# A change to a kernel

A Trainium2 kernel in raw Bass. Each change is traced through the code before it is run; then its result is given, and at the end why.

## The kernel

This version passes the check below. Parts that the changes do not touch are left out, as marked.

~~~python
from contextlib import ExitStack
import numpy as np
import concourse.bass as bass
from concourse import mybir
F32 = mybir.dt.float32
F32R = mybir.dt.float32r
I32 = mybir.dt.int32
U32 = mybir.dt.uint32
ALU = mybir.AluOpType
ACT = mybir.ActivationFunctionType
AXX = mybir.AxisListType.X
P = 128
B, L, D = 8, 512, 256
TT = L // P
DC = D // P
UC = 3 * DC
NF = L // 2 // P
HF = 64
E, TOPK, HID = 16, 4, 128
PARTS = TOPK + 1
# ... lines 21 to 77 left out
def after(eng, sem, value):
    if not isinstance(value, int) or value > 0:
        eng.wait_ge(sem, value)
# ... lines 81 to 84 left out
def build(nc, io, out):
    ctx = ExitStack()
    with ctx:
        def sb(name, shape, dt=F32):
            return ctx.enter_context(nc.sbuf_tensor(name, shape, dt))
        def sem(name):
            return ctx.enter_context(nc.semaphore(name))
        rows_d = nc.dram_tensor("expert_rows", [NROWS, ROW], F32, kind="Internal").ap()
        parts_d = nc.dram_tensor("token_parts", [NTOK * PARTS + NPAD, D], F32, kind="Internal").ap()
# ... lines 94 to 99 left out
        chan = sb("chan", [P, 5 * UC + DC])
        fpar = sb("fpar", [HF, 4])
        bout = sb("bout", [P, D])
        ident = sb("ident", [P, P])
# ... lines 104 to 107 left out
        dest = sb("dest", [P, TT * TOPK], I32)
        tile_at = sb("tile_at", [P, 3])
        b_in = chan[:, 0:UC]
        s_b = chan[:, 4 * UC:5 * UC]
        f_bias = chan[:, 5 * UC:5 * UC + DC]
        def tap(j, m):
            return chan[:, (1 + j) * UC + m:(1 + j) * UC + m + 1]
        xtok = sb("xtok", [P, TT, D])
        r = sb("r", [P, TT, D])
        stats = sb("stats", [P, TT, 6])
        var = sb("var", [P, TT])
        mdiff = sb("mdiff", [P, TT])
        msum = sb("msum", [P, TT])
# ... lines 121 to 127 stand in the diff
        lmax = sb("lmax", [P, TT])
        lg = sb("lg", [P, TT, E])
        ex = sb("ex", [P, TT, E])
        m8 = sb("m8", [P, TT, 8])
        i8 = sb("i8", [P, TT, 8], U32)
        den = sb("den", [P, TT])
        rden = sb("rden", [P, TT])
        onehot = sb("onehot", [P, TT, TOPK, E])
        maskp = sb("maskp", [P, 2 * TT + 1, E])
        base = sb("base", [P, E])
        slot_e = sb("slot_e", [P, TT, E])
        slot_f = sb("slot_f", [P, TT * TOPK])
        slot = [sb(f"slot{q}", [P, TT * TOPK], U32) for q in range(2)]
# ... lines 141 to 154 left out
        cnt_i = sb("cnt_i", [P, E], I32)
        ntl_i = sb("ntl_i", [P, E], I32)
# ... lines 157 to 166 left out
        with ExitStack() as half:
            def ab_(name, shape, dt=F32):
                return half.enter_context(nc.sbuf_tensor(name, shape, dt))
            def as_read(name, shape):
                with nc.sbuf_tensor(name, shape, F32) as place:
# ... lines 172 to 204 left out
        ob = [ob0[:, :, :], xtok[:, :, :]]
        more_parts = sb("more_parts", [P, PARTS * D])[:, :]
        yb = [early[:, t * PARTS * D:(t + 1) * PARTS * D] for t in range(TT - 1)] + [more_parts]
        s1 = [r, acc]
        bank = [ctx.enter_context(nc.psum_tensor(f"bank{q}", [P, 512], F32)) for q in range(8)]
        ld_net, ld_decay, ld_ident, ld_win, ld_chan, ld_fwd, ld_inv, ld_out, ld_ffn, ld_moe, ld_route, ld_dump = (
            sem(n) for n in ("ld_net", "ld_decay", "ld_ident", "ld_win", "ld_chan", "ld_fwd", "ld_inv", "ld_out",
                             "ld_ffn", "ld_moe", "ld_route", "ld_dump"))
        ld_xT, ld_xhi, pool_xlo = sem("ld_xT"), sem("ld_xhi"), sem("pool_xlo")
        ld_whi, win_lo = sem("ld_whi"), sem("win_lo")
        ld_xtok = sem("ld_xtok")
        ln_bn, ln_mv, ln_var, ln_sd, ln_rstd, ln_nmr = (
            sem(n) for n in ("ln_bn", "ln_mv", "ln_var", "ln_sd", "ln_rstd", "ln_nmr"))
        k_mm, k_arg, k_sin, k_filt, k_fwd, k_even, k_sum, zeroed = (
            sem(n) for n in ("k_mm", "k_arg", "k_sin", "k_filt", "k_fwd", "k_even", "k_sum", "zeroed"))
        pe_u, pe_fwd, pe_y, pe_x1T, pe_gate, pe_h, pe_zT, pe_o, pe_sh, pe_rank = (
            sem(n) for n in ("pe_u", "pe_fwd", "pe_y", "pe_x1T", "pe_gate", "pe_h", "pe_zT", "pe_o",
                             "pe_sh", "pe_rank"))
        act_u, act_s, act_even, act_x1T, act_exp, act_silu, act_zT, act_x1, act_row = (
            sem(n) for n in ("act_u", "act_s", "act_even", "act_x1T", "act_exp", "act_silu", "act_zT", "act_x1", "act_row"))
        dve_V, dve_mul, dve_prod, dve_Y, dve_conv, dve_z, dve_y, dve_lg, dve_aT, dve_top, dve_r, dve_acc, dve_slot, dve_row = (
            sem(n) for n in ("dve_V", "dve_mul", "dve_prod", "dve_Y", "dve_conv", "dve_z", "dve_y", "dve_lg", "dve_aT", "dve_top",
                             "dve_r", "dve_acc", "dve_slot", "dve_row"))
        pool_xb, pool_conv, pool_seen, dve_seen = (sem(n) for n in ("pool_xb", "pool_conv", "pool_seen", "dve_seen"))
        act_tap = sem("act_tap")
        scattered = sem("scattered")
        stored = [sem(f"stored{q}") for q in range(2)]
        tabled, padded, tab_made, tab_ready = sem("tabled"), sem("padded"), sem("tab_made"), sem("tab_ready")
        ld_xt = [sem(f"ld_xt{q}") for q in range(RING)]
        t_xT, t_h, t_aT, t_y = (sem(n) for n in ("t_xT", "t_h", "t_aT", "t_y"))
        t_xhi, t_xlo, t_sl, t_a, t_ahi, t_alo, t_yc = (
            sem(n) for n in ("t_xhi", "t_xlo", "t_sl", "t_a", "t_ahi", "t_alo", "t_yc"))
        ld_w13 = [sem(f"ld_w13_{n}") for n in range(NPART)]
# ... lines 238 to 247 stand in the diff
        SUMS = ((2, 3), (7, 6))
        SPREAD = E // (UNROLL // 2)
        LATE = 2
        LAST_B = NTURN - NTURN0 - 1
        block = ctx.enter_context(nc.Block())
        def batches(eng, body, first=3, end=B - 1):
            for i in range(first):
                body(i, i % 2, i // 2)
            with eng.Fori((first + 1) // 2, (end + 1) // 2) as h:
                body(2 * h - 1, 1, h - 1)
                body(2 * h, 0, h)
            for i in range(end, B + 1):
# ... lines 260 to 265 stand in the diff
            return isinstance(i, int) and i == 0
        def is1(i):
            return isinstance(i, int) and i == 1
        def has_next(i):
            return not (isinstance(i, int) and i >= B - 1)
        def two_next(i):
            return not (isinstance(i, int) and i >= B - 2)
        def is_end(i):
            return isinstance(i, int) and i == B - 1
        def has_this(i):
            return not (isinstance(i, int) and i == B)
        def tiles(eng, turn, first, between=None, last=None):
            def group(g, q, h, *b):
                for j in range(PAIRS):
                    turn(g, j, q, h)
                    if b:
                        last(*b, 2 * j)
                        last(*b, 2 * j + 1)
            for g in range(first):
                group(g, g % 2, g // 2)
                if between:
                    between(g)
            with eng.Fori(first // 2, (NTURN0 if last else NTURN) // 2) as h:
                group(2 * h, 0, h)
                group(2 * h + 1, 1, h)
            if last:
                half = NTURN0 // 2
                group(NTURN0, 0, half)
                group(NTURN0 + 1, 1, half, 0, 0, 0)
                with eng.Fori(1, (NTURN - NTURN0) // 2) as h:
                    group(2 * h + NTURN0, 0, h + half, 2 * h - 1, 1, h - 1)
                    group(2 * h + NTURN0 + 1, 1, h + half, 2 * h, 0, h)
            for j in range(AT_Y):
                turn(NTURN, j, 0, NTURN // 2)
            if last:
                for b in range(LAST_B, B + 1):
                    for u in range(UNROLL):
                        last(b, b % 2, b // 2, u)
# ... lines 304 to 312 left out
        def _(sp):
            for dst, name in ((pe, "c_pe"), (fw1, "W1"), (fpar[:, :], "fpar"), (fw2, "W2")):
                sp.dma_start(dst, io[name]).then_inc(ld_net, 16)
# ... lines 316 to 326 left out
            for dst, name in ((tri, "c_tri"), (eidx, "c_eidx"), (base0, "c_base"), (dest, "c_dest"), (tile_at, "c_tile")):
                sp.dma_start(dst[:, :], io[name]).then_inc(ld_route, 16)
            def load_xT(i):
                sp.wait_ge(pe_u, UC * i)
# ... lines 331 to 343 left out
            def body(i, q, h):
# ... lines 345 to 351 left out
                if isinstance(i, int) and i == GROUP_B[0] + 1:
                    sp.wait_ge(dve_conv, 2 * VC * B)
                    sp.wait_ge(pool_conv, 2 * DC * B)
                    sp.wait_ge(pe_u, UC * B)
# ... lines 356 to 377 left out
            first_row, pad_at, calls = [], [], []
            def turn(g, j, q, h):
# ... lines 380 to 398 left out
            def last(b, q, h, u):
                if isinstance(b, int) and u == 0:
                    if b == 0:
                        sp.wait_ge(stored[0], 16 * (B // 2))
                        sp.wait_ge(stored[1], 16 * (B // 2))
                    for n in range(UNROLL):
                        if b == 0:
                            sp.wait_ge(res_out[n], 16 * NTURN0)
                        if b == GROUP_B[0]:
                            sp.wait_ge(res_out[n], 16 * NTURN)
                if u % 2 == 0 and has_this(b):
                    t = u // 2
                    if not is0(b):
                        sp.wait_ge(ln_bn, TT * (B + b - 1) + t + 1)
                    sp.dma_start(yb[t],
                                 parts_d[bass.ds((b * L + t * P) * PARTS, P * PARTS), :].rearrange("(p k) d -> p (k d)", k=PARTS)
                                 ).then_inc(ld_last[t], 16)
            tiles(sp, turn, 8, lambda g: g == 2 and table_row(1), last)
            sp.wait_ge(f_ob, TT - TT // 2)
            sp.dma_start(out[B - 1, L // 2:, :].rearrange("(t p) d -> p t d", p=P), ob[(B - 1) % 2][:, TT // 2:, :]
                         ).then_inc(end_stored, 16)
            for q in range(2):
                sp.wait_ge(stored[q], 16 * B)
            sp.wait_ge(end_stored, 16)
        @block.gpsimd
        def _(pool):
# ... lines 425 to 432 left out
            def add_bias(i):
                pool.wait_ge(ld_xtok, 16 * (i + 1))
                nc.gpsimd.tensor_tensor(out=xtok[:, :, :], in0=xtok[:, :, :],
                                        in1=bout[:, :].unsqueeze(1).broadcast_to([P, TT, D]),
                                        op=ALU.add).then_inc(pool_xb, 1)
            def conv_x0(i, q):
                for c in range(DC):
                    dst = x0[q][:, c, :]
                    pool.wait_ge(act_tap, 2 * DC * i + DC + c + 1)
                    nc.gpsimd.tensor_tensor(out=dst, in0=dst, in1=prodA[:, c, :], op=ALU.add).then_inc(pool_conv, 1)
                    pool.wait_ge(pool_conv, 2 * (DC * i + c) + 1)
                    nc.gpsimd.tensor_tensor(out=dst, in0=dst, in1=up[VC + c][:, 2:], op=ALU.add).then_inc(pool_conv, 1)
# ... lines 445 to 452 left out
            def body(i, q, h):
# ... lines 454 to 466 left out
                if not is0(i):
                    pool.wait_ge(dve_slot, SLOT_N * i)
                    if has_this(i):
# ... lines 470 to 472 left out
                        for n in range(TT * TOPK):
# ... lines 474 to 476 left out
            def scatter(n, q):
                pool.indirect_dma_start(
                    out=rows_d, out_offset=bass.IndirectOffsetOnAxis(ap=slot[q][:, n:n + 1], axis=0),
                    in_=row[:, n // TOPK, n % TOPK, :], in_offset=None).then_inc(scattered, 16)
            batches(pool, body, 1, B - 3)
            def turn(g, j, q, h):
                pair = back(g, j, q, h, AT_Y)
                if pair:
# ... lines 485 to 487 left out
                    for u in (2 * v, 2 * v + 1):
                        pool.indirect_dma_start(
                            out=parts_d,
                            out_offset=bass.IndirectOffsetOnAxis(ap=xt[:, q_ * UNROLL + u, D + 1:D + 2].bitcast(U32), axis=0),
                            in_=ty[:, u, :], in_offset=None
                        ).then_inc(res_out[u], 16)
                if isinstance(g, int) and 2 <= g < 2 + TT * TOPK // LATE and j % (PAIRS // LATE) == 0:
                    if g == 2 and j == 0:
                        pool.wait_ge(act_row, TT * B)
# ... lines 497 to 503 stand in the diff
            def forward(f, src, done, i=0):
                for s in range(2):
                    if f == 1 and s == 1:
                        after(pe_e, dve_slot, SLOT_N * (i - 1))
                    ps = bank[SUMS[f][s]]
                    for part in range(2):
                        for t in range(2):
                            mm = te_.matmul(ps[:, part * D:(part + 1) * D],
                                            fwd[:, 2 * s + t, part * NF * P + f * P:part * NF * P + (f + 1) * P],
                                            src[:, 2 * s + t, :], start=(t == 0), stop=(t == 1))
                    mm.then_inc(done, 1)
            def project_u(i, pieces=range(UC)):
                for n in pieces:
# ... lines 517 to 519 left out
                    if n >= 2:
                        pe_e.wait_ge(act_u, UC * i + n - 1)
                    else:
                        after(pe_e, dve_acc, 2 * (i - 2))
                        after(pe_e, act_u, UC * (i - 1) + UC - 1 + n)
                    for c in range(DC):
                        for part, (w, x) in enumerate(((w_in_hi, xT_hi), (w_in_lo, xT_hi), (w_in_hi, xT_lo))):
                            mm = te_.matmul(bank[n % 2][:, :], w[:, c, m * P:(m + 1) * P], x[:, c, :],
                                            start=(c == 0 and part == 0), stop=(c == DC - 1 and part == 2))
                    mm.then_inc(pe_u, 1)
            def transpose_z(i):
# ... lines 531 to 534 left out
                for t in range(TT):
                    at = t // 2 + (t % 2) * 2 * P
                    for c in range(DC):
                        mm = te_.transpose(bank[6 + t // 2][:, (t % 2) * D + c * P:(t % 2) * D + (c + 1) * P],
                                           vc[:, c, at:at + 2 * P - 1:2], ident[:, :])
                    if t % 2:
                        mm.then_inc(pe_zT, 1)
            def project_out(i):
                pe_e.wait_ge(dve_y, DC * (i + 1))
                for t in range(TT):
                    for c in range(DC):
                        mm = te_.matmul(bank[4 + t // 2][:, (t % 2) * D:(t % 2 + 1) * D],
                                        yx[:, c, t * P:(t + 1) * P], w_out[:, c, :],
                                        start=(c == 0), stop=(c == DC - 1))
                    if t % 2:
                        mm.then_inc(pe_o, 1)
            pe_e.wait_ge(ld_net, 16 * 4)
            te_.matmul(bank[4][0:HF, :], fw1, pe, start=True, stop=True).then_inc(k_mm, 1)
# ... lines 553 to 555 left out
            te_.matmul(bank[5][0:HF, :], fw2, h1T, start=True, stop=True).then_inc(k_mm, 1)
            project_u(0, range(3, UC))
            pe_e.wait_ge(k_sin, 2)
            pe_e.wait_ge(zeroed, ZEROED)
            pe_e.wait_ge(ld_decay, 32)
            for t in range(TT):
                at = t // 2 + (t % 2) * 2 * P
                mm = te_.matmul(bank[2 + t // 2][:, (t % 2) * D:(t % 2 + 1) * D], h2T[:, at:at + 2 * P - 1:2],
                                fw3, start=True, stop=True)
                if t % 2:
                    mm.then_inc(k_mm, 1)
# ... lines 567 to 577 left out
            def body(i, q, h):
# ... lines 579 to 587 left out
                if not is0(i):
                    pe_e.wait_ge(act_x1, TT * i)
# ... lines 590 to 593 left out
                    for c in range(DC):
                        for t in range(TT):
                            mm = te_.transpose(bank[6 + c][:, t * P:(t + 1) * P],
                                               x1[1 - q][:, t, c * P:(c + 1) * P], ident[:, :])
                        mm.then_inc(pe_x1T, 1)
                if has_this(i):
                    after(pe_e, dve_r, 2 * i)
                    for f in range(NF):
                        pe_e.wait_ge(dve_Y, 2 * (NF * i + f + 1))
                        for c in range(DC):
                            for s in range(2):
                                for part in range(2):
                                    mm = te_.matmul(bank[4 + c][:, s * 2 * P:(s + 1) * 2 * P],
# ... lines 607 to 609 left out
                            if f == NF - 1:
                                mm.then_inc(pe_y, 1)
                if not is0(i):
                    pe_e.wait_ge(act_x1T, 2 * i)
                    if has_next(i):
                        pe_e.wait_ge(act_u, UC * (i + 2))
                    after(pe_e, dve_acc, 2 * (i - 1))
                    for t in range(TT):
                        for c in range(DC):
                            mm = te_.matmul(bank[0][:, t * E:(t + 1) * E], x1T[:, c, t * P:(t + 1) * P],
                                            gate[:, c, :], start=(c == 0), stop=(c == DC - 1))
                    mm.then_inc(pe_gate, 1)
                    if is_end(i):
                        project_out(i)
                    for n in range(2):
                        for c in range(DC):
                            mm = te_.matmul(bank[2 + n][:, :], sw13[:, c, n * HID:(n + 1) * HID], x1T[:, c, :],
                                            start=(c == 0), stop=(c == DC - 1))
                    mm.then_inc(pe_h, 1)
                if has_next(i):
                    transpose_z(i + 1)
                if has_this(i) and not is_end(i):
                    project_out(i)
                if not is0(i):
                    pe_e.wait_ge(dve_aT, i)
                    pe_e.wait_ge(dve_lg, 2 * i)
                    for t in range(TT):
                        mm = te_.matmul(bank[t // 2][:, (t % 2) * D:(t % 2 + 1) * D], aT[:, t * P:(t + 1) * P],
                                        sw2[:, :], start=True, stop=True)
                        if t % 2:
                            mm.then_inc(pe_sh, 1)
# ... lines 641 to 643 left out
                    for s in range(TT + 1):
                        at = TT - s
                        mm = te_.matmul(bank[6][:, 0:(TT + 1) * E], (ones if s else tri)[:, :],
                                        maskp[:, at:at + TT + 1, :].rearrange("p t e -> p (t e)"),
                                        start=(s == 0), stop=(s == TT))
                    mm.then_inc(pe_rank, 1)
            batches(pe_e, body)
            pe_e.wait_ge(ld_moe, 32)
            pe_e.wait_ge(lo_made, (W13 + W2) // LOW)
            pe_e.wait_ge(tab_ready, 32)
            pe_e.wait_ge(dve_acc, 2 * B)
            def products(parts, x, ps, first, last):
                (x_hi, x_lo), (w_hi, w_lo) = x, parts
                te_.matmul(ps, x_hi, w_hi, start=first, stop=False)
                te_.matmul(ps, x_hi, w_lo, start=False, stop=False)
                return te_.matmul(ps, x_lo, w_hi, start=False, stop=last)
            expert, calls = [], []
            def load_experts(g):
                calls.append(g)
                expert[:] = load_several(pe_e, tab_e[0:1, bass.ds(g * UNROLL, 2 * AT_Y + UNROLL)], 2 * AT_Y + UNROLL,
                                         f"expert{len(calls)}", E - 1)
            def turn(g, j, q, h):
                if j == 0:
                    load_experts(g)
                pair = back(g, j, q, h, 0)
                if pair:
                    for a in range(2):
                        at = q * UNROLL + 2 * j + a
                        pe_e.wait_ge(ld_xt[at], 16 * (h + 1))
                        for c in range(DC):
                            mm = te_.transpose(bank[j % 2][:, (a * DC + c) * P:(a * DC + c + 1) * P], xt[:, at, c * P:(c + 1) * P],
                                               ident[:, :])
                    mm.then_inc(t_xT, 1)
                pair = back(g, j, q, h, AT_H)
                if pair:
                    _, v, _, _, k = pair
                    pe_e.wait_ge(t_xlo, k + 1)
                    for a in range(2):
                        e = expert[2 * (j - AT_H + AT_Y) + a]
                        for c in range(DC):
                            at = bass.ds(e * (DC * 2 * HID) + c * 2 * HID, 2 * HID)
                            mm = products((w13_hi[:, at], w13_lo[:, at]),
                                          (xtT_hi[:, v % 2, a, c, :], xtT_lo[:, v % 2, a, c, :]),
                                          bank[2 + v % 2][:, a * 2 * HID:(a + 1) * 2 * HID], c == 0, c == DC - 1)
                    mm.then_inc(t_h, 1)
                pair = back(g, j, q, h, AT_Y)
                if pair:
                    _, v, _, _, k = pair
                    if isinstance(k, int) and k == 0:
                        pe_e.wait_ge(dve_slot, SLOT_N * B)
                    pe_e.wait_ge(t_alo, k + 1)
                    for a in range(2):
                        at = bass.ds(expert[2 * j + a] * D, D)
                        mm = products((w2_hi[:, at], w2_lo[:, at]), (taT_hi[:, v % 2, a, :], taT_lo[:, v % 2, a, :]),
                                      bank[6 + v % 2][:, a * D:(a + 1) * D], True, True)
                    mm.then_inc(t_y, 1)
                pair = back(g, j, q, h, AT_A)
                if pair:
                    _, v, _, _, k = pair
                    pe_e.wait_ge(t_a, 2 * (k + 1))
                    for a in range(2):
                        mm = te_.transpose(bank[4 + v % 2][:, a * P:(a + 1) * P], ta[:, v % 2, a, :], ident[:, :])
                    mm.then_inc(t_aT, 1)
# ... lines 707 to 713 stand in the diff
            sc.dma_start(chan[:, :], io["chan"]).then_inc(ld_chan, 16)
            sc.dma_start(ident[:, :], io["c_ident"]).then_inc(ld_ident, 16)
            sc.dma_start(fw3, io["W3b"]).then_inc(ld_decay, 16)
            sc.dma_start(decay[:, :, :], io["c_decay"].rearrange("(t p) d -> p t d", p=P)).then_inc(ld_decay, 16)
            act.wait_ge(ld_chan, 16)
            act.wait_ge(zeroed, ZEROED)
            def net_sin(n):
                act.wait_ge(k_arg, ARG_N * (n + 1))
                sc.activation((h1T, h2T[0:HF, :])[n], arg, ACT.Sin).then_inc(k_sin, 1)
            def short_conv(i, q):
                def first_tap(n):
                    m = ORDER[n]
                    act.wait_ge(act_u, UC * i + n + 1)
                    if n < 2:
                        after(act, pe_zT, 2 * i)
                    elif n < 4:
# ... lines 730 to 732 left out
                    dst = (x0[q], x1c, vc)[m // DC][:, m % DC, :]
                    sc.activation(dst, up[n][:, 0:L], ACT.Identity, bias=s_b[:, m:m + 1],
                                  scale=tap(0, m)).then_inc(act_s, 1)
                for n, m in enumerate(ORDER):
                    act.wait_ge(pe_u, UC * i + n + 1)
# ... lines 738 to 741 left out
                    sc.activation(up[n][:, 2:], bank[n % 2][:, :], ACT.Identity, bias=b_in[:, m:m + 1]
# ... lines 743 to 748 left out
            def x0_taps(i):
                after(act, dve_prod, 2 * NF * i)
                for n in range(VC, UC):
                    sc.activation(prodA[:, n - VC, :], up[n][:, 1:L + 1], ACT.Identity, scale=tap(1, ORDER[n])).then_inc(act_tap, 1)
                act.wait_ge(act_s, UC * (i + 1))
                for n in range(VC, UC):
                    act.wait_ge(act_tap, 2 * DC * i + n - VC + 1)
                    sc.activation(up[n][:, 2:], up[n][:, 2:], ACT.Identity, scale=tap(2, ORDER[n])).then_inc(act_tap, 1)
            def store_acc(i, q):
                act.wait_ge(dve_acc, 2 * (i + 1))
                sc.dma_start(parts_d[bass.ds(i * L * PARTS, L * PARTS), :].rearrange("(t p k) d -> p t k d", p=P, k=PARTS)[:, :, TOPK, :],
                             acc[:, :, :]).then_inc(stored[q], 16)
            def copy_zT(i):
                after(act, pe_fwd, 2 * NF * i)
                for h in range(2):
                    act.wait_ge(pe_zT, 2 * i + h + 1)
                    sc.copy(zt[:, 2 * h:2 * h + 2, :].rearrange("p t d -> p (t d)"), bank[6 + h][:, :]).then_inc(act_zT, 1)
            def copy_even(n, f, src, done):
                act.wait_ge(src, 2 * (NF * n + f) + 1)
                after(act, dve_V, 2 * (NF * (n - 1) + f + 1))
                sc.copy(even[:, f, :], bank[SUMS[f][0]][:, :]).then_inc(done, 1)
# ... lines 770 to 775 left out
            def body(i, q, h):
                if has_this(i):
                    copy_even(i, 0, pe_fwd, act_even)
                if not is0(i):
                    act.wait_ge(ln_nmr, i)
                    after(act, dve_acc, 2 * (i - 2))
                    for t in range(TT):
                        sc.activation(x1[1 - q][:, t, :], r[:, t, :], ACT.Identity, bias=nmr[:, t:t + 1],
                                      scale=rstd[:, t:t + 1]).then_inc(act_x1, 1)
# ... lines 785 to 792 left out
                if not is0(i):
                    for c in range(DC):
                        act.wait_ge(pe_x1T, 2 * (i - 1) + c + 1)
                        sc.copy(x1T[:, c, :], bank[6 + c][:, :]).then_inc(act_x1T, 1)
                if has_next(i):
                    x0_taps(i + 1)
                if not is0(i):
                    act.wait_ge(dve_lg, 2 * i)
                    sc.activation(ex[:, :, :], lg[:, :, :], ACT.Exp).then_inc(act_exp, 1)
                    act.wait_ge(pe_h, i)
                    after(act, pe_sh, 2 * (i - 1))
                    sc.activation(aT[:, :], bank[2][:, :], ACT.Silu).then_inc(act_silu, 1)
# ... lines 805 to 808 left out
                if has_this(i):
                    act.wait_ge(ln_var, i + 1)
                    sc.activation(sd[:, :], var[:, :], ACT.Sqrt).then_inc(ln_sd, 1)
            def fill_rows(i, q, ts=range(TT)):
                after(act, scattered, BATCH_ROWS * i)
                for t in ts:
                    sc.copy(row[:, t, :, 0:D], x1[q][:, t:t + 1, :].broadcast_to([P, TOPK, D])).then_inc(act_row, 1)
            batches(act, body)
            def turn(g, j, q, h):
                if isinstance(g, int) and g == 1:
                    fill_rows(B - 1, (B - 1) % 2, (j,))
                pair = back(g, j, q, h, 0)
                if pair:
                    _, v, _, _, k = pair
                    act.wait_ge(t_xT, k + 1)
                    sc.copy(xtT_hi[:, v % 2, :, :, :].rearrange("p a c t -> p (a c t)"), bank[v % 2][:, :]).then_inc(t_xhi, 1)
                pair = back(g, j, q, h, AT_H)
                if pair:
                    _, v, _, _, k = pair
                    act.wait_ge(t_h, k + 1)
                    sc.activation(tsl[:, v % 2, :, :], bank[2 + v % 2][:, :].rearrange("p (a n) -> p a n", a=2)[:, :, 0:HID],
                                  ACT.Silu).then_inc(t_sl, 1)
                pair = back(g, j, q, h, AT_Y)
                if pair:
                    g_, v, _, _, k = pair
                    act.wait_ge(t_y, k + 1)
                    for u in (2 * v, 2 * v + 1):
                        after(act, res_out[u], 16 * g_)
                    sc.copy(ty[:, 2 * v:2 * v + 2, :].rearrange("p a d -> p (a d)"), bank[6 + v % 2][:, :]).then_inc(t_yc, 1)
                pair = back(g, j, q, h, AT_A)
                if pair:
                    _, v, _, _, k = pair
# ... lines 841 to 863 stand in the diff
        @block.vector
        def _(dve):
            ve = nc.vector
            ve.memset(ones[:, :], 1.0).then_inc(zeroed, 1)
            for q in range(UC):
# ... lines 869 to 874 stand in the diff
            def net_arg(n):
                dve.wait_ge(k_mm, n + 1)
                after(dve, k_sin, n)
                ve.tensor_scalar(arg, bank[4 + n][0:HF, :], fpar[:, 2 * n:2 * n + 1], fpar[:, 2 * n + 1:2 * n + 2],
                                 ALU.add, ALU.mult).then_inc(k_arg, 1)
                dve.wait_ge(k_arg, ARG_N * n + 1)
                ve.tensor_scalar(turns, arg, 1.0 / (2 * np.pi), ROUND, ALU.mult, ALU.add).then_inc(k_arg, 1)
                dve.wait_ge(k_arg, ARG_N * n + 2)
                ve.tensor_scalar(turns, turns, ROUND, None, ALU.subtract).then_inc(k_arg, 1)
                for s, part in enumerate((PI2_HI, PI2_MID, PI2_LO)):
                    dve.wait_ge(k_arg, ARG_N * n + 3 + s)
                    ve.scalar_tensor_tensor(arg, turns, -part, arg, ALU.mult, ALU.add).then_inc(k_arg, 1)
                dve.wait_ge(k_arg, ARG_N * n + 6)
                ve.tensor_scalar(arg, arg, PI_MAX, -PI_MAX, ALU.min, ALU.max).then_inc(k_arg, 1)
            def conv(i, n):
                m = ORDER[n]
                dst = (None, x1c, vc)[m // DC][:, m % DC, :]
                dve.wait_ge(act_s, UC * i + n + 1)
                ve.scalar_tensor_tensor(dst, up[n][:, 1:L + 1], tap(1, m), dst, ALU.mult, ALU.add).then_inc(dve_conv, 1)
                dve.wait_ge(dve_conv, 2 * (VC * i + n) + 1)
                ve.scalar_tensor_tensor(dst, up[n][:, 2:L + 2], tap(2, m), dst, ALU.mult, ALU.add).then_inc(dve_conv, 1)
            def make_z(i):
                for c in range(DC):
                    dve.wait_ge(dve_conv, 2 * (VC * i + 3 + c))
                    ve.tensor_tensor(vc[:, c, :], vc[:, c, :], x1c[:, c, :], ALU.mult).then_inc(dve_z, 1)
            def fold(n, f, src, copied, dst, done):
                dve.wait_ge(src, 2 * (NF * n + f + 1))
                dve.wait_ge(copied, NF * n + f + 1)
                odd = bank[SUMS[f][1]][:, :]
                ve.tensor_tensor(dst[:, 0, 0:2 * D], even[:, f, :], odd, ALU.add).then_inc(done, 1)
                ve.tensor_tensor(dst[:, 1, 0:2 * D], even[:, f, :], odd, ALU.subtract).then_inc(done, 1)
            def norm_stats(src, t):
                ve.bn_stats(stats[:, t, :], src[:, t, :]).then_inc(ln_bn, 1)
            def norm_var(n):
                even, odd = stats[:, :, 0:3], stats[:, :, 3:6]
                dve.wait_ge(ln_bn, TT * (n + 1))
                ve.tensor_tensor(mdiff[:, :], even[:, :, 1], odd[:, :, 1], ALU.subtract).then_inc(ln_mv, 1)
                ve.tensor_tensor(msum[:, :], even[:, :, 1], odd[:, :, 1], ALU.add).then_inc(ln_mv, 1)
                ve.tensor_tensor(var[:, :], even[:, :, 2], odd[:, :, 2], ALU.add).then_inc(ln_mv, 1)
                dve.wait_ge(ln_mv, 5 * n + 1)
                ve.tensor_tensor(mdiff[:, :], mdiff[:, :], mdiff[:, :], ALU.mult).then_inc(ln_mv, 1)
                dve.wait_ge(ln_mv, 5 * n + 3)
                ve.tensor_scalar(var[:, :], var[:, :], 1.0 / D, EPS, ALU.mult, ALU.add).then_inc(ln_mv, 1)
                dve.wait_ge(ln_mv, 5 * (n + 1))
                ve.scalar_tensor_tensor(var[:, :], mdiff[:, :], 0.25, var[:, :], ALU.mult, ALU.add).then_inc(ln_var, 1)
            def norm_scales(n):
                dve.wait_ge(ln_sd, n + 1)
                ve.reciprocal(rstd[:, :], sd[:, :]).then_inc(ln_rstd, 1)
                dve.wait_ge(ln_rstd, n + 1)
                ve.scalar_tensor_tensor(nmr[:, :], msum[:, :], -0.5, rstd[:, :], ALU.mult, ALU.mult).then_inc(ln_nmr, 1)
# ... lines 925 to 931 left out
            dve.wait_ge(zeroed, ZEROED)
# ... lines 933 to 938 left out
            for h in range(2):
                dve.wait_ge(k_mm, 3 + h)
                ve.tensor_tensor(filt[:, 2 * h:2 * h + 2, :].rearrange("p t d -> p (t d)"), bank[2 + h][:, :],
                                 decay[:, 2 * h:2 * h + 2, :].rearrange("p t d -> p (t d)"), ALU.mult).then_inc(k_filt, 1)
# ... lines 943 to 946 left out
            def product(i, f):
# ... lines 948 to 956 left out
                ve.tensor_tensor(prodA[:, :, :], V[:, :, :], spec[:, f, :, :], ALU.mult).then_inc(dve_mul, 1)
                ve.tensor_tensor(split(prodB[:, :, :]), split(V[:, :, :]), split(spec[:, f, :, :])[:, :, ::-1, :],
                                 ALU.mult).then_inc(dve_mul, 1)
                dve.wait_ge(dve_mul, n + 2)
                ve.tensor_tensor(V[:, :, 0:D], prodA[:, :, 0:D], prodA[:, :, D:], ALU.subtract).then_inc(dve_prod, 1)
                ve.tensor_tensor(V[:, :, D:], prodB[:, :, 0:D], prodB[:, :, D:], ALU.add).then_inc(dve_prod, 1)
# ... lines 963 to 965 left out
                ve.tensor_tensor(Y[:, f, 0, :], V[:, 0, :], V[:, 1, :], ALU.add).then_inc(dve_Y, 1)
                ve.tensor_tensor(Y[:, f, 1, :], V[:, 0, :], V[:, 1, :], ALU.subtract).then_inc(dve_Y, 1)
            def body(i, q, h):
# ... lines 969 to 991 left out
                if not is0(i):
# ... lines 993 to 1003 left out
                    n0 = TOP_N * (i - 1)
# ... lines 1005 to 1020 left out
                    ve.tensor_reduce(out=maskp[:, TT:2 * TT, :], in_=onehot[:, :, :, :].rearrange("p t k e -> p t e k"),
                                     axis=AXX, op=ALU.add).then_inc(dve_top, 1)
# ... lines 1023 to 1044 left out
                if not is0(i):
                    if is_end(i):
                        low13(3)
                    n0 = SLOT_N * (i - 1)
# ... lines 1049 to 1057 left out
                    ve.tensor_reduce(out=slot_f[:, :], in_=onehot[:, :, :, :].rearrange("p t k e -> p (t k) e"),
                                     axis=AXX, op=ALU.add).then_inc(dve_slot, 1)
                    dve.wait_ge(dve_slot, n0 + 4)
# ... lines 1061 to 1079 left out
            def residual(i):
                after(dve, act_x1, TT * i)
                dve.wait_ge(pool_xb, i + 1)
                for a in range(2):
                    dve.wait_ge(pe_o, 2 * i + a + 1)
                    ve.tensor_tensor(r[:, 2 * a:2 * a + 2, :].rearrange("p t d -> p (t d)"), bank[4 + a][:, :],
                                     xtok[:, 2 * a:2 * a + 2, :].rearrange("p t d -> p (t d)"), ALU.add).then_inc(dve_r, 1)
# ... lines 1087 to 1090 left out
            def end_rows(i):
                after(dve, scattered, BATCH_ROWS * i)
                ve.tensor_tensor(row[:, :, :, D], m8[:, :, 0:TOPK], rden[:, :].unsqueeze(2).broadcast_to([P, TT, TOPK]),
                                 ALU.mult).then_inc(dve_row, 1)
# ... lines 1095 to 1097 left out
                ve.tensor_scalar(dest[:, :], dest[:, :], L * PARTS, None, ALU.add).then_inc(dve_row, 1)
            def table(g, end, parts=range(4)):
                for part in parts:
# ... lines 1101 to 1119 left out
                    if part == 3:
                        step(ve.tensor_scalar(trow[:, :], tskip[:, :], float(-P), tile_at[:, 1 + g:2 + g], ALU.mult, ALU.add))
                        step(ve.scalar_tensor_tensor(tab_col[g][:, 0:1], te[:, :], float(REGION[g]), trow[:, :], ALU.mult, ALU.add))
                        step(ve.tensor_scalar(tab_col[g][:, 1:2], te[:, :], float(E - 1), None, ALU.min))
                        ve.sem_inc(tab_made, 1)
            batches(dve, body)
            def turn(g, j, q, h):
                if isinstance(g, int) and g == 1:
# ... lines 1128 to 1131 left out
                if pair:
                    _, v, _, _, k = pair
                    dve.wait_ge(t_xhi, k + 1)
                    ve.tensor_tensor(xtT_lo[:, v % 2, :, :, :].rearrange("p a c t -> p (a c t)"), bank[v % 2][:, :],
# ... lines 1136 to 1138 left out
                if pair:
                    _, v, q_, _, k = pair
                    dve.wait_ge(t_sl, k + 1)
                    for a in range(2):
                        ve.scalar_tensor_tensor(ta[:, v % 2, a, :], bank[2 + v % 2][:, (2 * a + 1) * HID:(2 * a + 2) * HID],
                                                xt[:, q_ * UNROLL + 2 * v + a, D:D + 1], tsl[:, v % 2, a, :],
                                                ALU.mult, ALU.mult).then_inc(t_a, 1)
                pair = back(g, j, q, h, AT_A)
                if pair:
                    _, v, _, _, k = pair
                    dve.wait_ge(t_ahi, k + 1)
# ... lines 1150 to 1202 stand in the diff
    from concourse.bass_utils import run_bass_kernel_spmd
    a = {k.replace("L0_", ""): np.asarray(v) for k, v in inputs.items()}
    def cols(v):
        return v.reshape(-1, P).T
    lay = np.ascontiguousarray
    x, w1, w3 = a["attn_x"], a["ffn_w1"], a["ffn_w3"]
    arrays = {
        "x": lay(x),
        "xT": lay(x.transpose(0, 2, 1)),
        "W_in": lay(a["attn_W_in"]),
        "chan": lay(np.concatenate([cols(a["attn_b_in"])] + [cols(a["attn_short_w"][:, j]) for j in range(3)]
                                   + [cols(a["attn_short_b"]), cols(a["attn_filter_bias"])], axis=1)),
        "fpar": lay(np.stack([a["attn_b1"], a["attn_f1"], a["attn_b2"], a["attn_f2"]], axis=1)),
        "W1": lay(a["attn_W1"]),
        "W2": lay(a["attn_W2"]),
        "W3b": lay(np.concatenate([a["attn_W3"], a["attn_b3"][None, :]], axis=0)),
# ... lines 1219 to 1221 left out
        "w13": lay(np.concatenate([w1.transpose(0, 2, 1), w3.transpose(0, 2, 1)], axis=2)),
        "w2": lay(a["ffn_w2"].transpose(0, 2, 1)),
        "sw13": lay(np.concatenate([a["ffn_sw1"].T, a["ffn_sw3"].T], axis=1)),
# ... lines 1225 to 1234 left out
~~~

## The check

Each version is built for the chip and then run in the instruction-level simulator with its race detector on. The run must end, and the outputs must be finite and agree with the reference within bounds. A version can fail by a data race, a semaphore race, a deadlock, NaN or inf, wrong values, a read of memory that it has not written, or a refusal by the build. The simulator fills memory that was never written with NaN and refuses most reads of bytes that still belong to an earlier tile.

## Change 1, to the kernel above

~~~diff
--- before.py
+++ after.py
@@ -121,7 +121,7 @@
         sd = sb("sd", [P, TT])
         rstd = sb("rstd", [P, TT])
         nmr = sb("nmr", [P, TT])
-        root = sb("root", [P, TT])[:, :]
+        mhalf = sb("mhalf", [P, TT])
         x1 = [sb(f"x1_{q}", [P, TT, D]) for q in range(2)]
         row = sb("row", [P, TT, TOPK, ROW])
         x1T = sb("x1T", [P, DC, L])
@@ -238,10 +238,10 @@
         ld_w2, lo_made = sem("ld_w2"), sem("lo_made")
         res_out = [sem(f"res_out{u}") for u in range(UNROLL)]
         ld_last = [sem(f"ld_last{t}") for t in range(TT)]
-        f_s1, f_root, f_ob, end_stored = (sem(n) for n in ("f_s1", "f_root", "f_ob", "end_stored"))
+        f_add, f_root, f_ob, end_stored = (sem(n) for n in ("f_add", "f_root", "f_ob", "end_stored"))
+        pe_sum, act_sum = sem("pe_sum"), sem("act_sum")
         ARG_N, TOP_N, SLOT_N, TAB_N = 7, 2 * TT + 4, 5, 13
-        ROOT_N = 11
-        ZEROED = 6 + UC
+        ZEROED = 7 + UC
         BATCH_ROWS = 16 * TT * TOPK
         ORDER = [4, 5, 2, 3, 0, 1]
         VC = 2 * DC
@@ -260,6 +260,14 @@
                 body(i, i % 2, i // 2)
         def in_tail(b):
             return isinstance(b, int) and b >= LAST_B
+        def on_pe(b, t):
+            return t == 1 or (t == 3 and in_tail(b))
+        def pe_sums(b, t):
+            return LAST_B + 2 * (b - LAST_B) + (t + 1) // 2 if in_tail(b) else b + 1
+        def dve_adds(b, t):
+            if in_tail(b):
+                return 9 * LAST_B + 6 * (b - LAST_B) + 3 * (t // 2)
+            return 9 * b + 3 * (0, 0, 1, 2)[t]
         def at_end(b):
             return isinstance(b, int) and b == B
         def is0(i):
@@ -497,7 +505,13 @@
                         pool.wait_ge(dve_row, 3 * B)
                         pool.sem_inc(pool_seen, 1)
                     scatter((g - 2) * LATE + j // (PAIRS // LATE), (B - 1) % 2)
-            tiles(pool, turn, TT * TOPK // LATE + 2)
+            def last(b, q, h, u):
+                if is0(b) or u != (0 if isinstance(b, int) and in_tail(b - 1) else 1):
+                    return
+                pool.wait_ge(ln_var, B + b)
+                pool.wait_ge(act_x1, TT * (B + b - 1))
+                nc.gpsimd.tensor_tensor(out=rstd[:, :], in0=var[:, :], in1=mhalf[:, :], op=ALU.pow).then_inc(f_root, 1)
+            tiles(pool, turn, TT * TOPK // LATE + 2, None, last)
         @block.tensor
         def _(pe_e):
             te_ = nc.tensor
@@ -707,7 +721,19 @@
             def second_table(g):
                 if g == 2:
                     pe_e.wait_ge(tab_ready, 64)
-            tiles(pe_e, turn, 4, second_table)
+            def last(b, q, h, u):
+                t = u // 2
+                if u % 2 or not has_this(b) or not on_pe(b, t):
+                    return
+                pe_e.wait_ge(ld_last[t], 16 * (b + 1))
+                if not is0(b) and not (t == 3 and b == LAST_B):
+                    pe_e.wait_ge(act_sum, pe_sums(b - 1, t))
+                    pe_e.wait_ge(ln_bn, TT * (B + b - 1) + t + 1)
+                for k in range(PARTS):
+                    mm = te_.matmul(bank[4 + t // 2][:, D:], ident[:, :], yb[t][:, k * D:(k + 1) * D],
+                                    start=(k == 0), stop=(k == PARTS - 1))
+                mm.then_inc(pe_sum, 1)
+            tiles(pe_e, turn, 4, second_table, last)
         @block.scalar
         def _(act):
             sc = nc.scalar
@@ -841,23 +867,26 @@
                     act.wait_ge(t_aT, k + 1)
                     sc.copy(taT_hi[:, v % 2, :, :].rearrange("p a t -> p (a t)"), bank[4 + v % 2][:, 0:2 * P]).then_inc(t_ahi, 1)
             def last(b, q, h, u):
-                if u == 0 and isinstance(b, int) and in_tail(b - 1):
-                    act.wait_ge(ln_var, B + b)
-                    sc.activation(sd[:, :], var[:, :], ACT.Sqrt).then_inc(ln_sd, 1)
-                if u in (4, 5) and not is0(b):
-                    if u == 4:
-                        act.wait_ge(ln_nmr, B + b)
-                        act.wait_ge(stored[1 - q], 16 * (B // 2 + (h if q else h - 1)))
-                    for t in range(2 * u - 8, 2 * u - 6):
-                        if at_end(b) and t >= TT // 2:
-                            continue
-                        sc.activation(ob[1 - q][:, t, :], s1[1 - q][:, t, :], ACT.Identity, bias=nmr[:, t:t + 1],
-                                      scale=rstd[:, t:t + 1]).then_inc(act_x1, 1)
-                if u == 6 and at_end(b):
+                t = u // 2
+                if u % 2 and has_this(b) and on_pe(b, t):
+                    act.wait_ge(pe_sum, pe_sums(b, t))
+                    sc.copy(s1[q][:, t, :], bank[4 + t // 2][:, D:]).then_inc(act_sum, 1)
+                if is0(b):
+                    return
+                n = (1, 1, 2) if isinstance(b, int) and in_tail(b - 1) else (4, 5, 6)
+                if u == n[0]:
+                    act.wait_ge(ln_nmr, B + b)
+                    act.wait_ge(stored[1 - q], 16 * (B // 2 + (h if q else h - 1)))
+                for half in range(2):
+                    if u == n[half] and not (at_end(b) and half):
+                        for t in range(2 * half, 2 * half + 2):
+                            sc.activation(ob[1 - q][:, t, :], s1[1 - q][:, t, :], ACT.Identity, bias=nmr[:, t:t + 1],
+                                          scale=rstd[:, t:t + 1]).then_inc(act_x1, 1)
+                if u == n[2] and at_end(b):
                     act.wait_ge(act_x1, TT * 2 * B - TT // 2)
                     sc.dma_start(out[b - 1, 0:L // 2, :].rearrange("(t p) d -> p t d", p=P), ob[1 - q][:, 0:TT // 2, :]
                                  ).then_inc(stored[1 - q], 16)
-                elif u == 6 and not is0(b):
+                elif u == n[2]:
                     act.wait_ge(act_x1, TT * (B + b))
                     sc.dma_start(out[bass.ds(b - 1, 1)].rearrange("o (t p) d -> p (o t) d", p=P), ob[1 - q]).then_inc(stored[1 - q], 16)
             tiles(act, turn, 2, lambda g: g == 0 and store_acc(B - 1, (B - 1) % 2), last)
@@ -869,6 +898,7 @@
                 ve.memset(up[q][:, 0:2], 0.0).then_inc(zeroed, 1)
             ve.memset(h2T[HF:HF + 1, :], 1.0).then_inc(zeroed, 1)
             ve.memset(one_e[:, :], 1.0).then_inc(zeroed, 1)
+            ve.memset(mhalf[:, :], -0.5).then_inc(zeroed, 1)
             ve.memset(tab_e[:, :], 0).then_inc(zeroed, 1)
             ve.memset(maskp[:, 0:TT, :], 0.0).then_inc(zeroed, 1)
             ve.memset(maskp[:, 2 * TT:, :], 0.0).then_inc(zeroed, 1)
@@ -1150,53 +1180,44 @@
                     ve.tensor_tensor(taT_lo[:, v % 2, :, :].rearrange("p a t -> p (a t)"), bank[4 + v % 2][:, 0:2 * P],
                                      taT_hi[:, v % 2, :, :].rearrange("p a t -> p (a t)").bitcast(F32), ALU.subtract
                                      ).then_inc(t_alo, 1)
+            def sum_parts(b, q, t):
+                dve.wait_ge(ld_last[t], 16 * (b + 1))
+                dve.wait_ge(act_x1, TT * (B + b - 1))
+                n = dve_adds(b, t)
+                dst, part = s1[q][:, t, :], [yb[t][:, k * D:(k + 1) * D] for k in range(PARTS)]
+                ve.tensor_tensor(yb[t][:, 0:2 * D], yb[t][:, 0:2 * D], yb[t][:, 2 * D:4 * D], ALU.add).then_inc(f_add, 1)
+                dve.wait_ge(f_add, n + 1)
+                ve.tensor_tensor(dst, part[0], part[1], ALU.add).then_inc(f_add, 1)
+                dve.wait_ge(f_add, n + 2)
+                ve.tensor_tensor(dst, dst, part[4], ALU.add).then_inc(f_add, 1)
+                dve.wait_ge(f_add, n + 3)
+                norm_stats(s1[q], t)
+            def pe_stats(b, t):
+                dve.wait_ge(pe_sum, pe_sums(b, t))
+                ve.bn_stats(stats[:, t, :], bank[4 + t // 2][:, D:]).then_inc(ln_bn, 1)
+            def norm_end(b):
+                dve.wait_ge(f_root, b)
+                ve.scalar_tensor_tensor(nmr[:, :], msum[:, :], -0.5, rstd[:, :], ALU.mult, ALU.mult).then_inc(ln_nmr, 1)
             def last(b, q, h, u):
-                if isinstance(b, int) and in_tail(b - 1):
-                    if u == 0:
-                        norm_var(B + b - 1)
-                        dve.wait_ge(act_x1, TT * (B + b - 1))
-                        norm_scales(B + b - 1 - LAST_B)
-                    if u == 0 and at_end(b):
-                        dve.wait_ge(ln_nmr, 2 * B)
-                        dve.wait_ge(stored[1 - q], 16 * (B // 2 + h - 1))
-                        for t in range(TT // 2, TT):
-                            ve.tensor_scalar(ob[1 - q][:, t, :], s1[1 - q][:, t, :], rstd[:, t:t + 1], nmr[:, t:t + 1],
-                                             ALU.mult, ALU.add).then_inc(f_ob, 1)
-                elif not is0(b):
-                    norm_part(b - 1, u)
+                tail = isinstance(b, int) and in_tail(b - 1)
+                if not is0(b) and u == 0:
+                    norm_var(B + b - 1)
+                if not is0(b) and u == (0 if at_end(b) else 1 if tail else 2):
+                    norm_end(b)
+                if u == 0 and at_end(b):
+                    dve.wait_ge(ln_nmr, 2 * B)
+                    dve.wait_ge(stored[1 - q], 16 * (B // 2 + h - 1))
+                    for t in range(TT // 2, TT):
+                        ve.tensor_scalar(ob[1 - q][:, t, :], s1[1 - q][:, t, :], rstd[:, t:t + 1], nmr[:, t:t + 1],
+                                         ALU.mult, ALU.add).then_inc(f_ob, 1)
                 if not has_this(b):
                     return
-                if u % 2 == 0:
-                    t = u // 2
-                    dve.wait_ge(ld_last[t], 16 * (b + 1))
-                    dve.wait_ge(act_x1, TT * (B + b - 1))
-                    ve.tensor_reduce(out=s1[q][:, t, :], in_=yb[t].rearrange("p (k d) -> p d k", k=PARTS), axis=AXX, op=ALU.add
-                                     ).then_inc(f_s1, 1)
-                    dve.wait_ge(f_s1, b * TT + t + 1)
-                    norm_stats(s1[q], t)
-            def norm_part(b, u):
-                n0 = ROOT_N * b
-                if u == 0:
-                    norm_var(B + b)
-                if u == 1:
-                    dve.wait_ge(ln_var, B + b + 1)
-                    ve.tensor_scalar(root.bitcast(I32), var[:, :].bitcast(I32), 1, None, ALU.arith_shift_right
-                                     ).then_inc(f_root, 1)
-                    dve.wait_ge(f_root, n0 + 1)
-                    dve.wait_ge(act_x1, TT * (B + b))
-                    ve.tensor_scalar(rstd[:, :].bitcast(I32), root.bitcast(I32), -1.0, float(0x5f3759df), ALU.mult, ALU.add
-                                     ).then_inc(f_root, 1)
-                if u in (1, 2, 3):
-                    n = n0 + 2 + 3 * (u - 1)
-                    dve.wait_ge(f_root, n)
-                    ve.scalar_tensor_tensor(root, rstd[:, :], -0.5, rstd[:, :], ALU.mult, ALU.mult).then_inc(f_root, 1)
-                    dve.wait_ge(f_root, n + 1)
-                    ve.tensor_tensor(root, root, var[:, :], ALU.mult).then_inc(f_root, 1)
-                    dve.wait_ge(f_root, n + 2)
-                    ve.scalar_tensor_tensor(rstd[:, :], root, 1.5, rstd[:, :], ALU.add, ALU.mult).then_inc(f_root, 1)
-                if u == 3:
-                    dve.wait_ge(f_root, n0 + ROOT_N)
-                    ve.scalar_tensor_tensor(nmr[:, :], msum[:, :], -0.5, rstd[:, :], ALU.mult, ALU.mult).then_inc(ln_nmr, 1)
+                if u == 4:
+                    pe_stats(b, 1)
+                if u % 2 == 0 and not on_pe(b, u // 2):
+                    sum_parts(b, q, u // 2)
+                if u == 7 and on_pe(b, 3):
+                    pe_stats(b, 3)
             tiles(dve, turn, 2, None, last)
 def kernel(**inputs):
     import concourse.bacc as bacc
~~~

### Trace

1. Hunks in order.
 - `root` goes; `mhalf [P, TT]` comes, same size.
 - `f_s1` becomes `f_add`; `pe_sum` and `act_sum` are new; `ROOT_N` goes; `ZEROED` becomes `7 + UC`.
 - `on_pe`, `pe_sums`, `dve_adds` give owners and counts.
 - Pool gets a `last` that writes `rstd` by `ALU.pow` and increments `f_root`.
 - PE gets a `last`: five identity matmuls into `bank[4 + t // 2][:, D:]`, then `pe_sum`.
 - ACT `last` copies that bank half to `s1[q][:, t, :]` (`act_sum`); the Sqrt goes; output steps move to `n`.
 - DVE adds the `mhalf` memset.
 - DVE replaces `tensor_reduce` and `norm_part` by `sum_parts`, `pe_stats`, `norm_end`.

2. Initial bytes. Is `mhalf` written before Pool reads it? `ve.memset(mhalf[:, :], -0.5).then_inc(zeroed, 1)` adds one increment, and `ZEROED` grows by one. DVE waits for `zeroed` early; Pool waits `ln_var, B + b`, produced by DVE much later. The operands of the `pow` are SBUF fp32 tiles of equal shape, so no PSUM reaches Pool. This closes.

3. Counts for `pe_sum`. For b = 0 to LAST_B-1 only t=1 runs, giving b+1. At b=LAST_B, t=1 gives LAST_B+1 and t=3 gives LAST_B+2; the next b gives LAST_B+3 and +4. `LAST_B + 2 * (b - LAST_B) + (t + 1) // 2` matches. PE excuses t=3 at b=LAST_B from the reuse wait, which is right since bank 5's upper half had no earlier sum. The increments all come from PE in order.

4. Counts for `f_add`. Outside the tail three tiles of three adds make 9 per batch, with offsets 0, 3, 6 for t = 0, 2, 3. In the tail t = 0, 2 make 6 per batch, offsets 0 and 3. At b=LAST_B the base is 9*LAST_B. Each `n + 1`, `n + 2`, `n + 3` is met by exactly the preceding adds.

5. Scales. At b=1 Pool waits `ln_var` B+1 and `act_x1` TT*B, writes `rstd`, and `f_root` becomes 1; `norm_end(1)` waits for 1. At b=B, Pool acts at u=0 and DVE's `norm_end(B)` waits for B. Could `var` be rewritten while Pool reads it? The next `norm_var` follows `norm_end` on DVE, which waited for Pool. Could `rstd` be rewritten under ACT? The `act_x1` wait covers the former batch's outputs. Both close, and no cycle appears: at b=B Pool needs `act_x1` TT*(2B-1), which ACT reaches at b=B-1, u=1.

6. Reload of `yb[t]`. SP waits `ln_bn, TT*(B+b-1)+t+1`. DVE issues statistics as t0, t1 (u=4), t2, t3, and `pe_stats` waits for `pe_sum`, so PE has finished reading `yb[1]` before the increment. In the tail t=3 comes at u=7, still fourth. This closes.

7. Who reads `s1` after ACT now writes part of it? The passing version had DVE write every `s1[q][:, t, :]`. Now ACT does `sc.copy(s1[q][:, t, :], bank[4 + t // 2][:, D:]).then_inc(act_sum, 1)` for t=1, and for t=3 when `in_tail(b)`. The only wait on `act_sum` is PE's, `pe_e.wait_ge(act_sum, pe_sums(b - 1, t))`.

8. Follow the final trip. B=8, so b=7 has q=1 and t=3 is on PE (the tail loop runs LAST_B to B). ACT at b=7, u=7 waits `pe_sum` and writes `s1[1][:, 3, :]`. DVE at b=7, u=7 waits the same `pe_sum` and takes statistics from bank 5 itself, not from `s1`. At b=8, u=0, DVE runs `norm_var(15)`, `norm_end(8)`, then `ve.tensor_scalar(ob[1 - q][:, t, :], s1[1 - q][:, t, :], ...)` for t=2, 3, with 1-q = 1. So DVE reads `s1[1][:, 3, :]`, ACT's bytes.

9. Does anything order that read behind the ACT copy? `ln_nmr, 2*B` is DVE's own increment, after `f_root` 8. Pool's increment needs `ln_var` 16 (DVE, from statistics of PSUM) and `act_x1` TT*15, reached by ACT's outputs of batch 6 at b=7, u=1, ahead of the copy at u=7. `stored[1]` at 16*(4+4-1)=112 counts the odd stores up to batch 5. PE has no `last` work at b=8 (`not has_this(b)` returns), so its `act_sum` wait passes nothing on. No line closes it: a cross-engine read after write with no semaphore path.

10. ACT's own reads. In the tail ACT reads `s1[1-q][:, 1, :]` and t=3 at u=1 with waits on `ln_nmr` and `stored`, neither carrying `act_sum`. At b=LAST_B the read at u=4 is covered, since PE's u=2 wait on `act_sum` precedes the `pe_sum` that ACT waits for at u=3. For later b it is not; elsewhere the code waits on ACT's own `act_tap` before such a read.

11. The PSUM bank itself. In the tail, ACT's copy at u=7 and DVE's `bn_stats` at u=7 both wait only for `pe_sum` and both read bank 5. The Trainium skill's PSUM page counts a ScalarE read against a VectorE read of one bank and quadrant as a collision. For t=1 in the tail, ACT at u=3 and DVE at u=4 stand the same way on bank 4. In the loop, PE's `AT_A` transposes also write the lower half of banks 4 and 5; `AT_A` and `back` are left out, so their phase is not settled here.

12. Weighing. Counts, initial bytes and deadlock checks hold, and the arithmetic looks finite and right. The missing `act_sum` wait before DVE's final read of `s1[1][:, 3, :]` is present on every schedule, and the two unordered readers of banks 4 and 5 point to the same class. The values may well come out right by timing, but the race detector should report an unordered access first.

Verdict before the run: it fails with a data race (chance of passing: 8 in 100).

### Result

The version failed with a data race.

~~~text
PsumBankConflict: PSUM bank conflict (core 0): PE WRITE(bank4) and the earlier Activation READ(bank4) both use PSUM bank 4, partitions 0-31, and nothing orders them: the earlier instruction is Activation instruction #523 and engine PE is only synchronized with Activation instructions through #522.
Prior Instruction I-7451 : ACT TensorCopy wait:S[pe_sum]>=1 out=[dt.float32@r_set+256:[[1024, 128], [1, 256]]] in=[dt.float32@bank4_set+256:[[512, 128], [1, 256]]]  update:S[act_sum]++1
Current Instruction I-5600 :  PE Matmult wait:S[t_a]>=122 out=[dt.float32@bank4_set:[[512, 128], [1, 128]]] in=[dt.float32@ident_set:[[128, 128], [1, 128]], dt.float32@ta_set:[[512, 128], [1, 128]]] start_tensor_calc=True stop_tensor_calc=True is_transpose=True tile_size=(128, 128) tile_position=(0, 0) 
~~~

## Trying a fix

The current instruction is PE's `AT_A` transpose: `t_a>=122` gives k=60, writing `bank4` columns 0-127. The prior one is ACT's new `sc.copy(s1[q][:, t, :], ...)` for b=0, t=1 (`pe_sum>=1`), reading `bank4` from column 256. Nothing makes PE wait for `act_sum` 1 before its next turn; its new wait comes a batch later. Step 11 left this phase open. PE must wait for the copy after each sum. `bn_stats` on the bank is another reader, unordered with ACT and PE. Making PE wait for it would likely deadlock: at u=4 it follows DVE's own turn, which needs that transpose. Taking statistics from `s1` after `act_sum` leaves one bank reader and mends steps 9 and 10.

~~~diff
--- before.py
+++ after.py
@@ -734,4 +734,5 @@
                                     start=(k == 0), stop=(k == PARTS - 1))
                 mm.then_inc(pe_sum, 1)
+                pe_e.wait_ge(act_sum, pe_sums(b, t))
             tiles(pe_e, turn, 4, second_table, last)
         @block.scalar
@@ -1193,7 +1194,7 @@
                 dve.wait_ge(f_add, n + 3)
                 norm_stats(s1[q], t)
-            def pe_stats(b, t):
-                dve.wait_ge(pe_sum, pe_sums(b, t))
-                ve.bn_stats(stats[:, t, :], bank[4 + t // 2][:, D:]).then_inc(ln_bn, 1)
+            def pe_stats(b, q, t):
+                dve.wait_ge(act_sum, pe_sums(b, t))
+                norm_stats(s1[q], t)
             def norm_end(b):
                 dve.wait_ge(f_root, b)
@@ -1214,9 +1215,9 @@
                     return
                 if u == 4:
-                    pe_stats(b, 1)
+                    pe_stats(b, q, 1)
                 if u % 2 == 0 and not on_pe(b, u // 2):
                     sum_parts(b, q, u // 2)
                 if u == 7 and on_pe(b, 3):
-                    pe_stats(b, 3)
+                    pe_stats(b, q, 3)
             tiles(dve, turn, 2, None, last)
 def kernel(**inputs):
~~~

PE now issues no later bank write before ACT's copy has completed, and ACT needs nothing from PE beyond that sum, so no cycle appears. DVE's wait on `act_sum` orders its statistics and its final `s1` read, and through `ln_nmr` ACT's own reads. Counts stay as traced. The sum's own write into `bank4` rests on the `t_alo` wait of the preceding turn, likely enough. Pool's `pow` and left-out lines remain the risks, moderate against a patch that closes every printed path. Chance of passing: 82 in 100.

The patched version passed the check.

The run confirms that the patched version passes the check; it was not run on a chip. The patch cures the reported fault but adds more order than needed: PE waits for ACT's copy after each sum, even before stages on other banks and in the tail, where its next sum into that bank already waits. "leaves one bank reader" is true only of the sum; both `taT` copies still read banks 4 and 5. "unordered with ACT and PE" is too wide. In the loop, DVE's `t_ahi` wait in the turn just before `u == 4` puts `bn_stats` behind ACT's copy and behind that turn's transpose; whether a later transpose waits for it rests on offsets that are left out. In the tail only ACT's copy is unordered with it, since PE's next sum into the bank waits for `ln_bn`. That the sum's own write finds `bank4` free also rests on `AT_A` and `back`, which are left out; only the passing run supports it. The older `act_sum` wait is now redundant.

## Why change 1 failed

Different columns give no safety. The rule, from the message and the Trainium skill's PSUM page, is per bank and 32-partition quadrant. Before the change, `tensor_reduce` summed the parts in SBUF, and no printed line of the turns read the upper half of bank 4 or 5.

A chip is exposed too: the PSUM page measures TensorE writes against ScalarE reads on one bank and quadrant as a collision, disjoint columns included, whenever they overlap. This kernel on a chip: not run.

The trace in hindsight. The outcome was reached mainly by another cause. Steps 8 and 9 follow `s1[1][:, 3, :]`; the reported pair is in bank 4. Step 11 named PE's transposes but left their phase open, because `AT_A` and `back` are left out.

Step 12 is right that an unordered access is reported, but neither fault that it weighs, the `s1` read or the two readers, is the one reported.

Step 10 offers the `act_tap` wait as a model for ordering ACT's read behind ACT's write, which it is not: it guards the in-place overwrite of `up[n]`, which an earlier activation read.

Steps 5, 8 and 9 assume a value of `LAST_B`, which is not printed. The `s1` and two-reader faults were not reported; the patched version has neither, since `pe_stats` waits for `act_sum` and reads `s1`.

To carry over. When a change puts a new result in the free half of a PSUM bank, check that every access by another engine to any column of that bank and quadrant, read or write, is ordered with the new write and with the new read.
